# A change to a kernel

A Trainium2 kernel in raw Bass. Each change is traced through the code before it is run; then its result is given, and at the end why.

## The inputs

From the reference program:

~~~python
kernel_name = 'mk_xattn_ffn_d4_seqx_r4_8c924f'
~~~

The reference program's inputs, by name, type and shape:

~~~text
x: float32 [2, 1024, 256]
ctx_1024: float32 [2, 77, 256]
mask_BxS2_bf0: bool [2, 77]
mask_Bx1xSxS2_fk0: float32 [2, 1, 1024, 77]
L0_xattn_Wq: float32 [256, 256]
L0_xattn_bq: float32 [256]
L0_xattn_Wk: float32 [256, 256]
L0_xattn_bk: float32 [256]
L0_xattn_Wv: float32 [256, 256]
L0_xattn_bv: float32 [256]
L0_xattn_Wo: float32 [256, 256]
L0_xattn_bo: float32 [256]
L0_ffn_kernel: bfloat16 [256, 256]
L0_ffn_input_scale: float32 [1]
L0_ffn_kernel_scale: float32 [1]
L0_ffn_bias: bfloat16 [256]
L1_xattn_Wq: float32 [1024, 256]
L1_xattn_Wk: float32 [1024, 256]
L1_xattn_Wv: float32 [1024, 256]
L1_xattn_Wu: float32 [256, 1024]
L1_xattn_bu: float32 [256]
L1_xattn_qn_w: float32 [64]
L1_xattn_qn_b: float32 [64]
L1_xattn_kn_w: float32 [64]
L1_xattn_kn_b: float32 [64]
L1_ffn_router_w: float32 [8, 256]
L1_ffn_w1: float32 [8, 1024, 256]
L1_ffn_w2: float32 [8, 256, 1024]
L2_xattn_w1: float32 [256, 1024]
L2_xattn_b1: float32 [1024]
L2_xattn_w2: float32 [1024, 256]
L2_xattn_b2: float32 [256]
L2_xattn_g1: float32 [256]
L2_xattn_beta1: float32 [256]
L2_xattn_g2: float32 [256]
L2_xattn_beta2: float32 [256]
L2_xattn_g3: float32 [256]
L2_xattn_beta3: float32 [256]
L2_ffn_wg: float32 [256, 8]
L2_ffn_w1: float32 [8, 256, 512]
L2_ffn_w3: float32 [8, 256, 512]
L2_ffn_w2: float32 [8, 512, 256]
L3_xattn_Wq: float32 [256, 256]
L3_xattn_bq: float32 [256]
L3_xattn_Wk: float32 [256, 256]
L3_xattn_bk: float32 [256]
L3_xattn_Wv: float32 [256, 256]
L3_xattn_bv: float32 [256]
L3_xattn_Wo: float32 [256, 256]
L3_xattn_bo: float32 [256]
L3_ffn_clip_x: float32 [1]
L3_ffn_clip_down: float32 [1]
L3_ffn_w_gate: float32 [704, 256]
L3_ffn_w_up: float32 [704, 256]
L3_ffn_w_down: float32 [256, 704]
~~~

## The kernel

This version passes the check below. Parts that the changes do not touch are left out, as marked.

~~~python
from contextlib import ExitStack
import concourse.bass as bass
from concourse import mybir
F32 = mybir.dt.float32
F32R = mybir.dt.float32r
BF16 = mybir.dt.bfloat16
I32 = mybir.dt.int32
U8 = mybir.dt.uint8
ALU = mybir.AluOpType
ACT = mybir.ActivationFunctionType
AX = mybir.AxisListType
RMAX = bass.bass_isa.ReduceOp.max
P = 128
D = 256
KC = D // P
T = 2048
NT = T // P
B = 2
G = 4
GT = G * P
NG = NT // G
KEYS = 77
H = 16
# ... lines 24 to 27 left out
HB = BANK // KEYS
# ... lines 29 to 32 left out
WIDE = 64
# ... lines 34 to 40 left out
    def __init__(self, nc, ctx, i):
        def sb(name, shape, dt=F32):
            return ctx.enter_context(nc.sbuf_tensor("ww_" + name, shape, dt))
        self.nc, self.i = nc, i
        sem = Semaphores(nc, ctx, "ww_")
        self.wq, self.wk, self.wv = (sb(n, [P, KC, WC * P]) for n in ("wq", "wk", "wv"))
        self.wq_hi, self.wq_lo = sb("wq_hi", [P, KC, WC * P], F32R), sb("wq_lo", [P, KC, WC * P], F32R)
        self.wo, self.cols, self.bo = sb("wo", [P, WC, D]), sb("cols", [P, 4]), sb("bo", [1, D])
        self.mean = sb("mean", [P, 2, KC, H])
        self.qk_loaded, self.rest_loaded, self.chain_sem = sem("qk_loaded"), sem("rest_loaded"), sem("chain")
        self.rest = 0
# ... lines 52 to 90 left out
class WideKeys:
# ... lines 92 to 96 left out
    def __init__(self, nc, k, w):
        self.nc, self.k, self.w = nc, k, w
    def allocate(self, ctx):
        def sb(name, shape, dt=F32):
            return ctx.enter_context(self.nc.sbuf_tensor("wk_" + name, shape, dt))
        self.kbd, self.kb, self.vw = sb("kbd", [P, B, HK]), sb("kb", [P, B, HK]), sb("vw", [P, B, FC, D])
    def begin(self, ctx, sem):
        def sb(name, shape, dt=F32):
            return ctx.enter_context(self.nc.sbuf_tensor("wk_" + name, shape, dt))
# ... lines 106 to 111 left out
        self.ps = ctx.enter_context(self.nc.psum_tensor("wk_ps", [P, 2, BANK], F32))
# ... lines 113 to 165 left out
    def take(self, act, r):
# ... lines 167 to 196 left out
    def scaled_keys(self, act):
# ... lines 198 to 200 left out
        for b in range(B):
            for half in range(2):
                rows = slice(half * WIDE, (half + 1) * WIDE)
                nc.scalar.activation(self.kbd[rows, b, :].rearrange("p (c j n) -> p c j n", c=WC, j=2)[:, :, half, :],
                                     self.kt[rows, :, b * KEYS:(b + 1) * KEYS], ACT.Identity, bias=cols[rows, 1:2],
                                     scale=cols[rows, 0:1]).then_inc(self.key_ready, 1)
# ... lines 207 to 227 left out
    def scale(self, dve, j):
# ... lines 229 to 234 left out
def wide_attention(nc, k, w, keys):
    scale, width = WIDE ** -0.5, 2 * KEYS
    with ExitStack() as ctx:
        def sb(name, shape, dt=F32):
            return ctx.enter_context(nc.sbuf_tensor("L1_" + name, shape, dt))
        sem = Semaphores(nc, ctx, "L1_")
        sq = w.wv[:].rearrange("p k e -> p (k e)").rearrange("p (c n) -> p c n", c=WC)
        kbd, kb, vw = keys.kbd, keys.kb, keys.vw
        st, mv, pad = sb("st", [P, NT, 6]), sb("mv", [P, NT, 2]), sb("pad", [P, 1])
        var, rstd, tmp = sb("var", [P, NT]), sb("rstd", [P, NT]), sb("tmp", [P, NT])
# ... lines 245 to 250 left out
        mx, den = sb("mx", [P, 3, H]), sb("den", [P, 3, H])
        pT = sb("pT", [P, 2, FC, P])
        ps = ctx.enter_context(nc.psum_tensor("L1_ps", [P, 8, BANK], F32))
# ... lines 254 to 256 left out
        s_psum, s_taken, biased, max_ready, shifted = (sem("s_psum"), sem("s_taken"), sem("biased"), sem("max_ready"),
                                                       sem("shifted"))
        exp_ready, recip_ready, probs_ready = sem("exp_ready"), sem("recip_ready"), sem("probs_ready")
        pT_psum, pT_ready, out_psum, out_added = sem("pT_psum"), sem("pT_ready"), sem("out_psum"), sem("out_added")
        wide_select_ready, quarter_ready, dve_chain = sem("wide_select"), sem("quarter"), sem("dve_chain")
        next_ready = sem("next_ready")
# ... lines 263 to 290 left out
        def _(pe):
# ... lines 292 to 341 left out
            def turn_probs(n, lo, hi):
                flat = s[:, n % 3].rearrange("p h n -> p (h n)")
# ... lines 344 to 377 left out
            for n in range(NT):
                pe.wait_ge(probs_ready, n + 1)
# ... lines 380 to 399 left out
        def _(act):
            def rows_turned(t):
                r = place["row", t]
                act.wait_ge(ring_psum, r + 1)
                if t >= 2:
                    act.wait_ge(hT_lo_ready, t - 1)
                src = ring_bank(r)[:, 0:D].rearrange("p (c n) -> p c n", c=KC)
                nc.scalar.copy(hT_hi[:, t // 2 % 2, :, t % 2 * P:(t % 2 + 1) * P], src).then_inc(hT_hi_ready, 1)
                nc.scalar.copy(hT[:, t % 2], src).then_inc(ring_taken, 1)
            def part_taken(g):
                r = place["part", g]
                act.wait_ge(ring_psum, r + 1)
                if g:
                    act.wait_ge(ring_psum, place["var", g - 1] + 1)
                nc.scalar.copy(part[:], ring_bank(r)[:, 0:PAIR]).then_inc(ring_taken, 1)
            def variance_taken(g):
# ... lines 416 to 419 left out
                nc.scalar.copy(ssq[:], ring_bank(r)[:, 0:2 * H]).then_inc(ring_taken, 1)
# ... lines 421 to 426 left out
            def exponential(n):
                act.wait_ge(shifted, n + 1)
# ... lines 429 to 447 left out
            for n in range(NT):
# ... lines 449 to 467 left out
                if n + 7 < NT:
                    rows_turned(n + 7)
        @block.gpsimd
        def _(pool):
# ... lines 472 to 495 stand in the diff
            divide(0)
            shift(1)
            for n in range(NT):
# ... lines 499 to 502 left out
                if n + AHEAD < NT:
                    shift(n + AHEAD)
        @block.vector
        def _(dve):
            chain = Chain(dve, dve_chain, 0, pad[:])
            def normalise(t):
                if t >= G:
                    dve.wait_ge(ring_psum, place["row", t - G] + 1)
                nc.vector.tensor_scalar(h[:, t % G, :], k.x[:, t, :], mv[:, t, 0:1], rstd[:, t:t + 1],
                                        ALU.subtract, ALU.mult).then_inc(h_ready, 1)
            def rows_rest(t):
                dve.wait_ge(ring_taken, place["row", t] + 1)
# ... lines 515 to 517 left out
                nc.vector.tensor_tensor(hT_lo[:, t // 2 % 2, :, cs], hT[:, t % 2],
                                        hT_hi[:, t // 2 % 2, :, cs].bitcast(F32), ALU.subtract).then_inc(hT_lo_ready, 1)
            def query_scales(g):
                dve.wait_ge(ring_taken, place["var", g] + 1)
# ... lines 522 to 528 left out
            def take(n):
                dve.wait_ge(s_psum, n + 1)
                if n >= 3:
                    dve.wait_ge(pT_psum, 3 * (n - 3) + 3)
                dve.wait_ge(qrstd_ready, n // 2 + 1)
                for lo, hi in ((0, 2), (2, 3)):
                    hs = slice(lo * HB, min(hi * HB, H))
                    m = min(HB, hs.stop - hs.start)
                    by = qrstd[:, n // 2 % 2, n % 2 * H + hs.start:n % 2 * H + hs.stop].rearrange("p (b h) -> p b h", b=hi - lo)
                    nc.vector.tensor_tensor(s[:, n % 3, hs, :].rearrange("p (b h) n -> p b h n", b=hi - lo),
                                            ps[:, lo:hi, 0:m * KEYS].rearrange("p b (h n) -> p b h n", h=m),
                                            spread(by, 3, [P, hi - lo, m, KEYS]), ALU.mult).then_inc(s_taken, 1)
            def maximum(n):
                dve.wait_ge(biased, n + 1)
                nc.vector.tensor_reduce(mx[:, n % 3, :], s[:, n % 3], AX.X, ALU.max).then_inc(max_ready, 1)
            def denominators(n):
# ... lines 545 to 547 left out
                nc.vector.reciprocal(den[:, n % 3, :], den[:, n % 3, :]).then_inc(recip_ready, 1)
# ... lines 549 to 551 left out
            def next_statistics(n):
                dve.wait_ge(out_added, n + 1)
                nc.vector.bn_stats(k.st[:, n, :], k.x[:, n, :]).then_inc(next_ready, 1)
# ... lines 555 to 598 left out
            dve.wait_ge(next_ready, NT)
class Attention:
    def __init__(self, tag, wq, wk, wv, wo, bo, bq, bk, bv, mask, mask_is_bool, beside=None, constants=()):
        self.tag, self.wq, self.wk, self.wv, self.wo, self.bo = tag, wq, wk, wv, wo, bo
        self.bq, self.bk, self.bv = bq, bk, bv
        self.mask, self.mask_is_bool, self.beside = mask, mask_is_bool, beside
        self.scale, self.constants = 16 ** -0.5, constants
class Chain:
    def __init__(self, eng, sem, base=0, pad=None):
        self.eng, self.sem, self.base, self.pad, self.n = eng, sem, base, pad, 0
# ... lines 609 to 614 left out
    def wait_apart(self):
        self.wait()
        self(self.eng.memset(self.pad, 0.0))
def spread(ap, axis, shape):
    return ap.unsqueeze(axis).broadcast_to(shape)
class Semaphores:
    def __init__(self, nc, ctx, tag):
        self.nc, self.tag, self.held = nc, tag, []
        ctx.callback(self.clear)
    def __call__(self, name):
        self.held.append(self.nc.alloc_semaphore(self.tag + name))
        return self.held[-1]
    def clear(self):
        self.nc.clear_and_free_semaphores(self.held)
        self.nc.all_engine_barrier()
# ... lines 630 to 641 left out
    chain(nc.vector.scalar_tensor_tensor(out=t, in0=t, scalar=-0.703952253, in1=v, op0=ALU.mult, op1=ALU.mult))
    chain.wait()
    chain(nc.vector.scalar_tensor_tensor(out=r, in0=t, scalar=1.68191391, in1=r, op0=ALU.add, op1=ALU.mult))
# ... lines 645 to 647 left out
    chain(nc.vector.scalar_tensor_tensor(out=t, in0=t, scalar=CUBIC, in1=v, op0=ALU.mult, op1=ALU.mult))
    chain.wait()
    chain(nc.vector.scalar_tensor_tensor(out=t, in0=t, scalar=CUBIC * -10.0 / 3.0, in1=t, op0=ALU.add, op1=ALU.mult))
    chain.wait()
    chain(nc.vector.scalar_tensor_tensor(out=r, in0=t, scalar=1.875, in1=r, op0=ALU.add, op1=ALU.mult))
class Norm:
    STEPS = G + 3 + RSQRT_STEPS
    def __init__(self, nc, ctx, tag):
        def sb(name, shape):
            return ctx.enter_context(nc.sbuf_tensor(tag + name, shape, F32))
        self.nc = nc
        self.st, self.mv, self.pad = sb("st", [P, G, 6]), sb("mv", [P, G, 2]), sb("pad", [P, 1])
        self.var, self.rstd, self.tmp = sb("var", [P, G]), sb("rstd", [P, G]), sb("tmp", [P, G])
    def __call__(self, chain, source, out, done):
# ... lines 662 to 673 left out
        for u in range(G):
            nc.vector.tensor_scalar(out(u), source(u), self.mv[:, u, 0:1], self.rstd[:, u:u + 1],
                                    ALU.subtract, ALU.mult).then_inc(done, 1)
# ... lines 677 to 693 left out
def fp8_product(nc, k, i, keys):
    with ExitStack() as ctx:
        def sb(name, shape, dt=F32):
            return ctx.enter_context(nc.sbuf_tensor("f8_" + name, shape, dt))
        sem = Semaphores(nc, ctx, "f8_")
# ... lines 699 to 705 left out
        bias = sb("bias", [P, D], BF16)
        ident = sb("ident", [P, P], BF16)
        st, mv, pad = sb("st", [P, NT, 6]), sb("mv", [P, NT, 2]), sb("pad", [P, 1])
        var, rstd, tmp = sb("var", [P, NT]), sb("rstd", [P, NT]), sb("tmp", [P, NT])
# ... lines 710 to 726 left out
        def _(sp):
# ... lines 728 to 730 left out
            sp.dma_start(bias[:], i["L0_ffn_bias"].partition_broadcast(P)).then_inc(loaded, 16)
        @block.vector
        def _(dve):
# ... lines 734 to 751 left out
            def normalise(g):
                if g >= 2:
                    dve.wait_ge(hf_ready, g - 1)
                for u in range(G):
                    t = g * G + u
                    nc.vector.tensor_scalar(hb[:, g % 2, u, :], k.x[:, t, :], mv[:, t, 0:1], rstd[:, t:t + 1],
                                            ALU.subtract, ALU.mult).then_inc(hb_ready, 1)
            def biased(g):
# ... lines 760 to 796 left out
        def _(act):
            def scaled(g):
# ... lines 799 to 801 left out
                nc.scalar.activation(hf[:, g % 2], hb[:, g % 2].rearrange("p u d -> p (u d)"), ACT.Copy,
                                     scale=inverse[:, 0:1]).then_inc(hf_ready, 1)
# ... lines 804 to 870 left out
        def sb(name, shape, dt=F32):
            return ctx.enter_context(nc.sbuf_tensor(tag + name, shape, dt))
        sem = Semaphores(nc, ctx, tag)
# ... lines 874 to 876 left out
        mx = sb("rmx", [P, NT])
        den = sb("rden", [P, NT])
# ... lines 879 to 885 left out
        max_ready, shifted, exp_ready, chain_sem = sem("r_max"), sem("r_shifted"), sem("r_exp"), sem("r_chain")
# ... lines 887 to 951 left out
def top2_experts(nc, k, i):
    with ExitStack() as ctx:
        def sb(name, shape, dt=F32):
            return ctx.enter_context(nc.sbuf_tensor("t2_" + name, shape, dt))
        sem = Semaphores(nc, ctx, "t2_")
        rows = nc.dram_tensor("t2_rows", (ROWS, D), F32, kind="Internal").ap()
        total = nc.dram_tensor("t2_total", (ROWS, D), F32, kind="Internal").ap()
        ps = ctx.enter_context(nc.psum_tensor("t2_ps", [P, 8, BANK], F32))
# ... lines 960 to 1044 left out
            def turn(j):
                pe.wait_ge(gathered[j % 3], 32 * (j // 3 + 1))
                if j >= 2:
                    pe.wait_ge(hT_lo_ready, j - 1)
                for u in range(2):
                    for kc in range(KC):
                        ins = nc.tensor.transpose(ps_t(j)[:, kc, u * P:(u + 1) * P], hg[:, j % 3, u, kc * P:(kc + 1) * P],
                                                  k.ident[:])
                ins.then_inc(hT_psum, 1)
# ... lines 1054 to 1158 left out
def keep_busy(nc, out, filler, count):
    for _ in range(count):
        nc.tensor.matmul(out, filler[:, 0:P], filler[:], start=True, stop=True)
def dispatch_to_tiles(nc, k, i, ctx, sem, ps, rows, total, experts, index, slot_gate, experts_ready, index_ready,
                      rows_stored, load_weights, gather_rows):
    def sb(name, shape, dt=F32):
        return ctx.enter_context(nc.sbuf_tensor("t2d_" + name, shape, dt))
# ... lines 1166 to 1171 left out
    mx, den = sb("mx", [P, NT]), sb("den", [P, NT])
    mv = sb("mv", [P, NT, 2])
    var, rstd, tmp, pad = sb("var", [P, NT]), sb("rstd", [P, NT]), sb("tmp", [P, NT]), sb("pad", [P, 1])
    empty = sb("empty", [P, 2, D])
    before8, before, ones = sb("before8", [P, E, E]), sb("before", [P, P]), sb("ones", [P, P], BF16)
# ... lines 1177 to 1183 left out
    tiles, first, last = sb("tiles", [P, E]), sb("first", [P, E]), sb("last", [P, E])
# ... lines 1185 to 1187 left out
    own, gate = sb("own", [P, 2, NT, E]), sb("gate", [P, 2, NT])
# ... lines 1189 to 1194 left out
    logits_psum, shifted, exp_ready = sem("d_logits"), sem("d_shifted"), sem("d_exp")
# ... lines 1196 to 1257 left out
            def turn(g):
                if g >= 2:
                    pe.wait_ge(hT_ready, g - 1)
                for u in range(G):
                    t = g * G + u
                    pe.wait_ge(h_ready, t + 1)
                    for kc in range(KC):
                        ins = nc.tensor.transpose(ps[:, 2 * (g % 2) + kc, u * P:(u + 1) * P],
                                                  h[:, t, kc * P:(kc + 1) * P], k.ident[:])
                ins.then_inc(hT_psum, 1)
# ... lines 1268 to 1427 left out
BT = NT // B
# ... lines 1429 to 1432 left out
    scale = float(D) ** -0.5
    with ExitStack() as ctx:
        def sb(name, shape, dt=F32):
            return ctx.enter_context(nc.sbuf_tensor("tb_" + name, shape, dt))
        sem = Semaphores(nc, ctx, "tb_")
# ... lines 1438 to 1440 left out
        ctx_rows, after = sb("ctx_rows", [KEYS, B, D]), sb("after", [P, P])
# ... lines 1442 to 1449 left out
        st, mv, pad = sb("st", [P, 2 * DUO, 6]), sb("mv", [P, 2 * DUO, 2]), sb("pad", [P, 1])
        var, tmp = sb("var", [P, 2 * DUO]), sb("tmp", [P, 2 * DUO])
        rstd, shift = sb("rstd", [P, 4, 2, 2 * DUO]), sb("shift", [P, 4, 2, 2 * DUO])
        mx, cmx = sb("mx", [P, DUO]), sb("cmx", [P, DUO])
        nmx, cnmx = sb("nmx", [P, DUO]), sb("cnmx", [P, DUO])
        den, cden, rden = sb("den", [P, 2, DUO]), sb("cden", [P, 2, DUO]), sb("rden", [P, 2, DUO])
        ps = ctx.enter_context(nc.psum_tensor("tb_ps", [P, 8, BANK], F32))
        after_loaded, affine_loaded, rows_loaded = sem("after_loaded"), sem("affine_loaded"), sem("rows_loaded")
        turned_loaded, w1_loaded, w2_loaded = sem("turned_loaded"), sem("w1_loaded"), sem("w2_loaded")
        moments_ready, rows_ready = [sem(f"moments{m}") for m in range(4)], [sem(f"rows{m}") for m in range(4)]
# ... lines 1460 to 1464 left out
        next_ready = sem("next_ready")
# ... lines 1466 to 1901 left out
TURNS = 2
class ChoiceMarks:
    CUT = (0, 2, 8)
    def __init__(self, nc, sb, sem, place):
        self.nc, self.place = nc, place
        self.hi, self.here = sb("hi", [P, NT, E]), sb("here", [P, NT, E, CSLOTS])
        self.s0, self.s1, self.s2 = (sb(n, [P, NT * E], BF16) for n in ("s0", "s1", "s2"))
        self.eighth, self.tile_no, self.lane_no = sb("eighth", [P, CSLOTS]), sb("tile_no", [P, NT]), sb("lane_no", [P, 1])
        self.here_ready, self.scores_ready, self.lanes_ready = sem("here_ready"), sem("scores_ready"), sem("mark_lanes")
# ... lines 1911 to 1921 left out
        shape = [P, NT, n, CSLOTS]
# ... lines 1923 to 1943 left out
    def sb(name, shape, dt=F32):
        return ctx.enter_context(nc.sbuf_tensor("ct_" + name, shape, dt))
# ... lines 1946 to 1951 left out
    mx, den = sb("mx", [P, NT]), sb("den", [P, NT])
    mv = sb("mv", [P, NT, 2])
    var, rstd, tmp, pad = sb("var", [P, NT]), sb("rstd", [P, NT]), sb("tmp", [P, NT]), sb("pad", [P, 1])
    ones, before = sb("ones", [P, P]), sb("before", [P, P])
    ones_b, before_b = sb("ones_b", [P, P], BF16), sb("before_b", [P, P], BF16)
    lane_probs, hit = sb("lane_probs", [P, P]), sb("hit", [P, VALUES, P])
    apart, own = sb("apart", [P, P], I32), sb("own", [P, P], BF16)
# ... lines 1959 to 1969 left out
    logits_psum, shifted, exp_ready = sem("c_logits"), sem("c_shifted"), sem("c_exp")
    count_ready, total_ready, marks_ready, ranks_psum = sem("c_count"), sem("c_total"), sem("c_marks"), sem("c_ranks")
    probs_ready, turned_psum, thr_ready, limit_psum = sem("c_probs"), sem("c_turned"), sem("c_thr"), sem("c_limit")
# ... lines 1973 to 2011 left out
            def turn(g):
                if g >= 2:
                    pe.wait_ge(hT_ready, g - 1)
                for u in range(G):
                    t = g * G + u
                    pe.wait_ge(h_ready, t + 1)
                    for kc in range(KC):
                        ins = nc.tensor.transpose(ps[:, 2 * (g % 2) + kc, u * P:(u + 1) * P],
                                                  h[:, t, kc * P:(kc + 1) * P], k.ident[:])
                ins.then_inc(hT_psum, 1)
# ... lines 2022 to 2173 left out
def choice_experts(nc, k, i, down):
    with ExitStack() as ctx:
        def sb(name, shape, dt=F32):
            return ctx.enter_context(nc.sbuf_tensor("ch_" + name, shape, dt))
        sem = Semaphores(nc, ctx, "ch_")
        rows = nc.dram_tensor("ch_rows", (T, D), F32, kind="Internal").ap()
        total = nc.dram_tensor("ch_total", (T, D), F32, kind="Internal").ap()
        k.choice_total = total
        ps = ctx.enter_context(nc.psum_tensor("ch_ps", [P, 8, BANK], F32))
# ... lines 2183 to 2215 left out
        GROUPS = E * TURNS
# ... lines 2217 to 2225 left out
        chain_sem = sem("chain")
# ... lines 2227 to 2268 left out
        def _(pe):
# ... lines 2270 to 2278 left out
            def turn(s):
                pe.wait_ge(routed_ready, s + 1)
                pe.wait_ge(index_ready, min((s + TURNS - 1) // TURNS + 1, E))
                if s:
                    pe.wait_ge(hT_lo_ready, s)
                for u in range(G):
                    for kc in range(KC):
                        ins = nc.tensor.transpose(ps_t(kc)[:, u * P:(u + 1) * P], hg[:, s % 3, u, kc * P:(kc + 1) * P],
                                                  k.ident[:])
                ins.then_inc(hT_psum, 1)
# ... lines 2289 to 2381 left out
        def _(dve):
# ... lines 2383 to 2400 left out
            def routed(s):
                dve.wait_ge(gathered[s % 3], 16 * G * (s // 3 + 1))
                own = hg[:, s % 3]
# ... lines 2404 to 2468 left out
IC = -(-IH // P)
# ... lines 2470 to 2474 left out
class DownWeights:
    STEPS = 14
    def __init__(self, nc, i):
        self.nc, self.i = nc, i
    def allocate(self, ctx):
        nc = self.nc
        def sb(name, shape, dt=F32):
            return ctx.enter_context(nc.sbuf_tensor("qw_" + name, shape, dt))
        sem = Semaphores(nc, ctx, "qw_")
        self.wq, self.wdq = sb("wq", [P, 2, IC, D], BF16), sb("wdq", [P, KC, IH], BF16)
        self.w_scale, self.w_inv = sb("w_scale", [P, 2, IC]), sb("w_inv", [P, 2, IC])
        self.d_scale, self.d_inv = sb("d_scale", [P, KC]), sb("d_inv", [P, KC])
        self.loaded, self.down_loaded, self.cleared = sem("loaded"), sem("down_loaded"), sem("cleared")
        self.w_inv_ready, self.w_rounded, self.w_clipped = sem("w_inv"), sem("w_rounded"), sem("w_clipped")
        self.chain_sem, self.ready = sem("chain"), sem("ready")
    def begin(self, ctx):
        def sb(name, shape, dt=F32):
            return ctx.enter_context(self.nc.sbuf_tensor("qw_" + name, shape, dt))
# ... lines 2493 to 2505 left out
    def largest(self, dve, step):
# ... lines 2507 to 2509 left out
        nc.vector.tensor_reduce(self.w_scale[:, m, lo:lo + IC // 2], self.w[:, m, lo:lo + IC // 2, :], AX.X, ALU.max,
                                apply_absolute_value=True).then_inc(self.chain_sem, 1)
# ... lines 2512 to 2515 left out
    def scales(self, dve, scale, inv, after):
        nc = self.nc
        dve.wait_ge(self.chain_sem, after)
        nc.vector.tensor_scalar(scale, scale, 1.0 / QMAX, None, ALU.mult).then_inc(self.chain_sem, 1)
        dve.wait_ge(self.chain_sem, after + 1)
        nc.vector.reciprocal(inv, scale).then_inc(self.w_inv_ready, 1)
    def clip(self, dve, v, out, rounded, count):
# ... lines 2523 to 2526 left out
        nc.vector.tensor_scalar(out, v, ROUNDER, None, ALU.subtract).then_inc(self.ready, 1)
# ... lines 2528 to 2546 left out
    def round(self, act, n):
        nc = self.nc
        act.wait_ge(self.w_inv_ready, 1 if n < 2 * IC else 2)
        if n < 2 * IC:
            part = self.w[:, n // IC, n % IC, :]
            nc.scalar.activation(part, part, ACT.Copy, scale=self.w_inv[:, n // IC, n % IC:n % IC + 1], bias=ROUNDER
                                 ).then_inc(self.w_rounded, 1)
        else:
# ... lines 2555 to 2565 stand in the diff
        sem = Semaphores(nc, ctx, "q8_")
        wq, wdq, w_scale, d_scale = down.wq, down.wdq, down.w_scale, down.d_scale
# ... lines 2568 to 2576 stand in the diff
        peaks = sb("peaks", [P, IC * NG])
        hq, y = sb("hq", [P, 2, IC, GT], BF16), sb("y", [P, 2, 2, D])
        ps = ctx.enter_context(nc.psum_tensor("q8_ps", [P, 4, BANK], F32))
# ... lines 2580 to 2586 stand in the diff
        g_psum, u_psum, silu_ready, hh_ready = sem("g_psum"), sem("u_psum"), sem("silu_ready"), sem("hh_ready")
        rounded, clipped, hq_act, hq_dve = sem("rounded"), sem("clipped"), sem("hq_act"), sem("hq_dve")
        y_psum, y_taken, x_added, stored = sem("y_psum"), sem("y_taken"), sem("x_added"), sem("stored")
# ... lines 2590 to 2596 stand in the diff
                turns.append((dst[:, kc, 0:IH], [(wq[0:chunk_rows(c), m, c, kc * P:(kc + 1) * P], P, c * P, chunk_rows(c))
                                                 for c in range(IC)], IH))
        W1_TURNS = len(turns)
        x_turn = {}
        def rows_turned(g):
            x_turn[g] = len(turns)
# ... lines 2603 to 2613 stand in the diff
        def ps_u(q):
            return ps[:, 2 + q % 2, :]
        def ps_half(n):
            return ps_y[:, n % 2, :].rearrange("p (u d) -> p u d", u=2)
        @block.sync
        def _(sp):
# ... lines 2620 to 2622 left out
            for n in range(2 * NG):
                ts = slice(2 * n, 2 * n + 2)
                sp.wait_ge(x_added, n + 1)
                sp.dma_start(tokens[:, ts, :], k.x[:, ts, :]).then_inc(stored, 16)
            sp.wait_ge(stored, 16 * 2 * NG)
        @block.gpsimd
        def _(pool):
            nc.gpsimd.tensor_copy(ident[:], k.ident[:]).then_inc(ident_ready, 1)
# ... lines 2631 to 2634 left out
            for n in range(2):
                pool.wait_ge(amax_ready, n + 1)
                nc.gpsimd.partition_all_reduce(amax_all[:, n:n + 1], top[:, n:n + 1], P, RMAX).then_inc(amax_all_ready, 1)
        @block.tensor
        def _(pe):
            def turn(j):
                if j >= 2:
                    pe.wait_ge(turn_taken, j - 1)
                for src, rows, at, cols in turns[j][1]:
                    ins = nc.tensor.transpose(ps_w[0:rows, j % 2, at:at + cols], src, ident[0:cols, 0:cols])
                ins.then_inc(turn_psum, 1)
            def turn_group(g):
                pe.wait_ge(x_ready, g + 1)
                for kc in range(KC):
                    turn(x_turn[g] + kc)
            def layer1(g, c):
                q, gs = g * IC + c, slice(g * GT, (g + 1) * GT)
                if q >= 2:
                    pe.wait_ge(hh_ready, q - 1)
                for out_, wT, done in ((ps_g(q), wgT, g_psum), (ps_u(q), wuT, u_psum)):
                    for kc in range(KC):
                        ins = nc.tensor.matmul(out_, wT[:, kc, c * P:(c + 1) * P], xqT[:, kc, gs],
                                               start=(kc == 0), stop=(kc == KC - 1))
                    ins.then_inc(done, 1)
# ... lines 2659 to 2671 stand in the diff
            for g in range(NG):
                for c in range(IC):
# ... lines 2674 to 2679 stand in the diff
            pe.wait_ge(row_taken, 1)
            for n in range(2 * NG):
                g = n // 2
                pe.wait_ge(hq_act, (g + 1) * HALF_C)
                pe.wait_ge(hq_dve, (g + 1) * (IC - HALF_C))
# ... lines 2685 to 2693 left out
        def _(act):
            def take(j):
                dst, _, width = turns[j]
                act.wait_ge(turn_psum, j + 1)
                nc.scalar.copy(dst, ps_w[0:dst.shape[0], j % 2, 0:width]).then_inc(turn_taken, 1)
            def round_rows(g):
                gs = slice(g * G, (g + 1) * G)
                nc.scalar.activation(h[:, gs, :], h[:, gs, :], ACT.Copy, scale=x_inverse[:, 0:1], bias=ROUNDER
                                     ).then_inc(x_rounded, 1)
# ... lines 2703 to 2718 stand in the diff
            for kc in range(KC):
                take(x_turn[0] + kc)
            act.wait_ge(scale_ready, 1)
            for g in range(NG):
                for c in range(IC):
# ... lines 2724 to 2726 left out
                        act.wait_ge(hh_ready, q - 1)
                    nc.scalar.activation(silu[:, q % 2, :], ps_g(q), ACT.Silu, scale=w_scale[:, 0, c:c + 1]
# ... lines 2729 to 2734 stand in the diff
            act.wait_ge(x_inv_ready, 2)
            for c in range(IC):
                round_hidden(0, c)
            for g in range(NG):
                for c in range(IC):
                    if g + 1 < NG:
                        round_hidden(g + 1, c)
                    if c < HALF_C:
# ... lines 2743 to 2745 left out
                        nc.scalar.activation(hq[:, g % 2, c, :], hh[:, c, g * GT:(g + 1) * GT], ACT.Copy, bias=-ROUNDER
                                             ).then_inc(hq_act, 1)
        @block.vector
        def _(dve):
            chain = Chain(dve, chain_sem, 0, pad[:])
            def clip_rows(g):
                gs = slice(g * G, (g + 1) * G)
                dve.wait_ge(x_rounded, g + 1)
                clip_rounded(nc, chain, h[:, gs, :].rearrange("p t d -> p (t d)"),
                             hq_x[:, gs, :].rearrange("p t d -> p (t d)"))
                chain.wait()
                dve.sem_inc(x_ready, 1)
            def input_scale(n):
                dve.wait_ge(amax_all_ready, n + 1)
                dve.wait_ge(sigmoid_ready, 1)
                chain(nc.vector.scalar_tensor_tensor(out=x_scale[:, n:n + 1], in0=amax_all[:, n:n + 1], scalar=1.0 / QMAX,
                                                     in1=clip[:, n:n + 1], op0=ALU.mult, op1=ALU.mult))
# ... lines 2763 to 2778 stand in the diff
            nc.vector.tensor_copy(d_row[:], ps_y[:, 0, 0:D]).then_inc(row_taken, 1)
            dve.wait_ge(row_taken, 1)
# ... lines 2781 to 2795 left out
            nc.vector.tensor_reduce(top[:, 1:2], peaks[:], AX.X, ALU.max).then_inc(amax_ready, 1)
# ... lines 2797 to 2808 left out
            for g in range(NG):
# ... lines 2810 to 2816 left out
                for c in range(HALF_C, IC):
                    v = hh[:, c, g * GT:(g + 1) * GT]
                    dve.wait_ge(clipped, g * IC + c + 1)
                    nc.vector.tensor_scalar(hq[:, g % 2, c, :], v, ROUNDER, None, ALU.subtract).then_inc(hq_dve, 1)
# ... lines 2821 to 2828 left out
def row_statistics(nc, chain, dve, x, tiles, st, mv, var, rstd, tmp):
    for t in tiles:
        chain(nc.vector.bn_stats(st[:, t, :], x[:, t, :]))
    chain.wait_apart()
    row_moments(nc, chain, tiles, st, mv, var, rstd, tmp)
def row_moments(nc, chain, tiles, st, mv, var, rstd, tmp):
    for t in tiles:
        ins = nc.vector.bn_aggr(mv[:, t, :], st[:, t, :])
    chain(ins)
    chain.wait()
    ts = slice(tiles[0], tiles[-1] + 1)
    chain(nc.vector.tensor_scalar(var[:, ts], mv[:, ts, 1], EPS, None, ALU.add))
# ... lines 2841 to 2847 stand in the diff
            return ctx.enter_context(nc.sbuf_tensor(a.tag + name, shape, dt))
        sem = Semaphores(nc, ctx, a.tag)
# ... lines 2850 to 2860 left out
        st, mv, pad = sb("st", [P, NT, 6]), sb("mv", [P, NT, 2]), sb("pad", [P, 1])
        var, rstd, tmp = sb("var", [P, NT]), sb("rstd", [P, NT]), sb("tmp", [P, NT])
        h, hT = sb("h", [P, NT, D]), sb("hT", [P, 2, KC, GT])
        qT = sb("qT", [P, HC16, T])
        s, mx = sb("s", [P, G, H, KEYS]), sb("mx", [P, G, H])
# ... lines 2866 to 2871 left out
        ps = ctx.enter_context(nc.psum_tensor(a.tag + "ps", [P, 8, BANK], F32))
# ... lines 2873 to 2882 left out
        s_psum, s_taken, max_ready, shifted, exp_ready = (sem("s_psum"), sem("s_taken"), sem("max_ready"),
                                                          sem("shifted"), sem("exp_ready"))
# ... lines 2885 to 2887 left out
        next_ready = sem("next_ready")
# ... lines 2889 to 2908 left out
        def _(sp):
            def rows(g):
                ts = slice(g * G, (g + 1) * G)
                sp.dma_start(k.x[:, ts, :], source.rearrange("(t p) d -> p t d", p=P)[:, ts, :]).then_inc(x_loaded[g], 16)
# ... lines 2913 to 2926 left out
            if a.mask_is_bool:
                sp.dma_start(mask_u8[:], a.mask.partition_broadcast(P)).then_inc(o_loaded, 16)
            else:
                sp.dma_start(neg[:], a.mask.rearrange("(t p) n -> p t n", p=P)).then_inc(o_loaded, 16)
# ... lines 2931 to 2944 left out
        def _(pe):
# ... lines 2946 to 2999 left out
            def turn_probs(n, lo, hi):
                flat = s[:, n % G].rearrange("p h n -> p (h n)")
# ... lines 3002 to 3071 left out
        def _(act):
            def rows_turned(g):
                act.wait_ge(hT_psum, g + 1)
                if g >= 2:
                    act.wait_ge(q_psum, (g - 1) * HC16)
                nc.scalar.copy(hT[:, g % 2], ps[:, 4:6, :]).then_inc(hT_ready, 1)
            def queries_taken(g):
                for c in range(HC16):
                    act.wait_ge(q_psum, g * HC16 + c + 1)
                    nc.scalar.activation(qT[:, c, g * GT:(g + 1) * GT], ps[:, 6 + c, :], ACT.Identity,
                                         bias=bq[:, c:c + 1]).then_inc(q_ready, 1)
            def output_turned(n):
                act.wait_ge(oT_psum, n + 1)
                for c in range(HC16):
                    nc.scalar.activation(oT[:, n % 2, c, :], ps[:, 7, c * P:(c + 1) * P], ACT.Identity,
                                         bias=cols[:, 1, c:c + 1]).then_inc(oT_ready, 1)
            constants(act)
            nc.scalar.activation(touched[:], k.head_mask16[:, 0:1], ACT.Exp).then_inc(table_ready, 1)
            nc.scalar.copy(periods[:], spread(k.ident[0:KEYS, 0:KEYS], 1, [KEYS, 3, KEYS])).then_inc(periods_ready, 1)
# ... lines 3091 to 3093 left out
            def exponential(n):
                act.wait_ge(shifted, n + 1)
# ... lines 3096 to 3107 left out
            for n in range(NT):
# ... lines 3109 to 3115 left out
                nc.scalar.copy(pT[:, n % 2, 8:FC, :], ps[:, 4, 0:2 * P].rearrange("p (f t) -> p f t", f=2)
                               ).then_inc(pT_ready, 1)
                if n:
# ... lines 3119 to 3124 stand in the diff
            constants(pool)
            if first:
# ... lines 3127 to 3134 left out
            for n in range(NT):
                pool.wait_ge(h_ready, n + 1)
                pool.wait_ge(max_ready, n + 1)
                nc.gpsimd.tensor_tensor(s[:, n % G], s[:, n % G], spread(mx[:, n % G, :], 2, [P, H, KEYS]),
                                        ALU.subtract).then_inc(shifted, 1)
                nc.gpsimd.tensor_tensor(k.x[:, n, :], k.x[:, n, :], bo[:], ALU.add).then_inc(bo_added, 1)
        @block.vector
        def _(dve):
# ... lines 3143 to 3147 left out
            def normalise(tiles):
                for t in tiles:
                    nc.vector.tensor_scalar(h[:, t, :], k.x[:, t, :], mv[:, t, 0:1], rstd[:, t:t + 1],
                                            ALU.subtract, ALU.mult).then_inc(h_ready, 1)
# ... lines 3152 to 3170 left out
            if first:
# ... lines 3172 to 3174 left out
                nc.vector.tensor_scalar(k.own_key[:], k.own_key[:], a.scale, None, ALU.mult).then_inc(own_key_ready, 1)
# ... lines 3176 to 3201 left out
            def take(n):
# ... lines 3203 to 3213 left out
                if n >= G:
                    dve.wait_ge(shifted, n - G + 1)
                nc.vector.tensor_reduce(mx[:, n % G, :], s[:, n % G], AX.X, ALU.max).then_inc(max_ready, 1)
# ... lines 3217 to 3229 left out
            def next_statistics(n):
                dve.wait_ge(out_added, n + 1)
                nc.vector.bn_stats(k.st[:, n, :], k.x[:, n, :]).then_inc(next_ready, 1)
            take(0)
            normalise(range(NT - G, NT))
            take(1)
            take(2)
            for n in range(NT):
# ... lines 3238 to 3241 left out
                if n + AHEAD < NT:
                    take(n + AHEAD)
                if n >= 2 and not a.beside:
# ... lines 3245 to 3250 stand in the diff
                next_statistics(NT - 2)
            add(NT - 1)
            if a.beside:
                dve.wait_ge(out_added, NT)
            else:
                next_statistics(NT - 1)
                dve.wait_ge(next_ready, NT)
def program(nc, i, out):
    k = Shared()
    with ExitStack() as ctx:
        def sb(name, shape, dt=F32):
            return ctx.enter_context(nc.sbuf_tensor(name, shape, dt))
        k.x = sb("x", [P, NT, D])
        k.ident = sb("ident", [P, P])
# ... lines 3265 to 3270 left out
        k.st = sb("st", [P, NT, 6])
        k.own_head = sb("own_head", [P, FC, 3])
        k.own_key = sb("own_key", [P, 2])
        handed = Semaphores(nc, ctx, "handed_")
        k.x_back = [handed(f"x_back{m}") for m in range(BT // DUO)]
        constants = [
            (k.ident[:], i["ident"]), (k.ctxT[:], i["ctxT"].rearrange("(c p) n -> p c n", p=P)),
            (k.head_mask16[:], i["head_mask16"]), (k.head_select[:], i["head_select"]), (k.center[:], i["center"]),
            (k.block_mean[:], i["block_mean"]), (k.head_mask64[:], i["head_mask64"])]
        early = ctx.enter_context(ExitStack())
        middle, late = ctx.enter_context(ExitStack()), ctx.enter_context(ExitStack())
# ... lines 3282 to 3287 stand in the diff
                bv=i["L0_xattn_bv"], bo=i["L0_xattn_bo"], mask=i["mask_BxS2_bf0"], mask_is_bool=True, beside=wide,
                constants=constants), i["x"]),
            lambda: wide_keys.allocate(middle),
# ... lines 3291 to 3293 left out
            lambda: early.close(),
            lambda: top2_experts(nc, k, i),
# ... lines 3296 to 3306 stand in the diff
            stage()
def kernel(**inputs):
# ... lines 3309 to 3318 left out
    give("x", src.pop("x").reshape(T, D))
# ... lines 3320 to 3353 left out
~~~

## The check

Each version is built for the chip and then run in the instruction-level simulator with its race detector on. The run must end, and the outputs must be finite and agree with the reference within bounds. A version can fail by a data race, a semaphore race, a deadlock, NaN or inf, wrong values, a read of memory that it has not written, or a refusal by the build. The simulator fills memory that was never written with NaN and refuses most reads of bytes that still belong to an earlier tile.

## Change 1, to the kernel above

~~~diff
--- before.py
+++ after.py
@@ -472,24 +472,18 @@
             nc.gpsimd.memset(wide_select[:], 0.0).then_inc(wide_select_ready, 1)
             pool.wait_ge(wide_select_ready, 1)
             nc.gpsimd.tensor_copy(wide_select[:, :, 0:H], k.head_select[:]).then_inc(wide_select_ready, 1)
-            HALVES = (slice(0, H // 2), slice(H // 2, H))
             def add_bias(n):
                 pool.wait_ge(s_taken, 2 * n + 2)
-                for hs in HALVES:
-                    own = s[:, n % 3, hs, :].rearrange("p h n -> p (h n)")
-                    ins = nc.gpsimd.tensor_tensor(own, own, kb[:, n // BT, hs.start * KEYS:hs.stop * KEYS], ALU.add)
-                ins.then_inc(biased, 1)
-            def by_row(n, row, op):
-                for hs in HALVES:
-                    ins = nc.gpsimd.tensor_tensor(s[:, n % 3, hs, :], s[:, n % 3, hs, :],
-                                                  spread(row[:, n % 3, hs], 2, [P, H // 2, KEYS]), op)
-                return ins
+                flat = s[:, n % 3].rearrange("p h n -> p (h n)")
+                nc.gpsimd.tensor_tensor(flat, flat, kb[:, n // BT, :], ALU.add).then_inc(biased, 1)
             def shift(n):
                 pool.wait_ge(max_ready, n + 1)
-                by_row(n, mx, ALU.subtract).then_inc(shifted, 1)
+                nc.gpsimd.tensor_tensor(s[:, n % 3], s[:, n % 3], spread(mx[:, n % 3, :], 2, [P, H, KEYS]), ALU.subtract
+                                        ).then_inc(shifted, 1)
             def divide(n):
                 pool.wait_ge(recip_ready, n + 1)
-                by_row(n, den, ALU.mult).then_inc(probs_ready, 1)
+                nc.gpsimd.tensor_tensor(s[:, n % 3], s[:, n % 3], spread(den[:, n % 3, :], 2, [P, H, KEYS]), ALU.mult
+                                        ).then_inc(probs_ready, 1)
             add_bias(0)
             shift(0)
             add_bias(1)
@@ -2555,11 +2549,35 @@
             kc = n - 2 * IC
             nc.scalar.activation(self.wd[:, kc, :], self.wd[:, kc, :], ACT.Copy, scale=self.d_inv[:, kc:kc + 1], bias=ROUNDER
                                  ).then_inc(self.w_rounded, 1)
+class NormalRows:
+    GROUPS = NG - 1
+    def __init__(self, nc):
+        self.nc = nc
+    def allocate(self, ctx):
+        def sb(name, shape, dt=F32):
+            return ctx.enter_context(self.nc.sbuf_tensor("qr_" + name, shape, dt))
+        self.h, self.mv, self.peaks = sb("h", [P, NT, D]), sb("mv", [P, NT, 2]), sb("peaks", [P, NG])
+        self.var, self.rstd, self.tmp, self.shift = (sb(n, [P, NT]) for n in ("var", "rstd", "tmp", "shift"))
+        sem = Semaphores(self.nc, ctx, "qr_")
+        self.moments_ready, self.rows_ready, self.peaks_ready = sem("moments"), sem("rows"), sem("peaks")
+    def moments(self, chain, st, tiles):
+        nc, ts = self.nc, slice(tiles[0], tiles[-1] + 1)
+        row_moments(nc, chain, tiles, st, self.mv, self.var, self.rstd, self.tmp)
+        nc.vector.scalar_tensor_tensor(out=self.shift[:, ts], in0=self.mv[:, ts, 0], scalar=-1.0, in1=self.rstd[:, ts],
+                                       op0=ALU.mult, op1=ALU.mult).then_inc(self.moments_ready, 1)
+    def normalise(self, act, x, t):
+        act.wait_ge(self.moments_ready, t // G + 1)
+        self.nc.scalar.activation(self.h[:, t, :], x[:, t, :], ACT.Identity, bias=self.shift[:, t:t + 1],
+                                  scale=self.rstd[:, t:t + 1]).then_inc(self.rows_ready, 1)
+    def peak(self, g):
+        rows = self.h[:, g * G:(g + 1) * G, :].rearrange("p t d -> p (t d)")
+        self.nc.vector.tensor_reduce(self.peaks[:, g:g + 1], rows, AX.X, ALU.max, apply_absolute_value=True
+                                     ).then_inc(self.peaks_ready, 1)
 def clip_rounded(nc, chain, v, out):
     chain(nc.vector.tensor_scalar(v, v, ROUNDER - QMAX - 1.0, ROUNDER + QMAX, ALU.max, ALU.min))
     chain.wait()
     chain(nc.vector.tensor_scalar(out, v, ROUNDER, None, ALU.subtract))
-def int8_feed_forward(nc, k, i, out, down):
+def int8_feed_forward(nc, k, i, out, down, normal):
     with ExitStack() as ctx:
         def sb(name, shape, dt=F32):
             return ctx.enter_context(nc.sbuf_tensor("q8_" + name, shape, dt))
@@ -2568,9 +2586,8 @@
         d_wide, d_row, clip = sb("d_wide", [P, KC, P]), sb("d_row", [P, D]), sb("clip", [P, 2])
         wgT, wuT = sb("wgT", [P, KC, IC * P], BF16), sb("wuT", [P, KC, IC * P], BF16)
         wdT, ident = sb("wdT", [P, IC, D], BF16), sb("ident", [P, P], BF16)
-        mv, pad = sb("mv", [P, NT, 2]), sb("pad", [P, 1])
-        var, rstd, tmp, shift = sb("var", [P, NT]), sb("rstd", [P, NT]), sb("tmp", [P, NT]), sb("shift", [P, NT])
-        h, hq_x, xqT = sb("h", [P, NT, D]), sb("hq_x", [P, NT, D], BF16), sb("xqT", [P, KC, T], BF16)
+        h, pad = normal.h, sb("pad", [P, 1])
+        hq_x, xqT = sb("hq_x", [P, NT, D], BF16), sb("xqT", [P, KC, T], BF16)
         top, amax_all = sb("top", [P, 2]), sb("amax_all", [P, 2])
         x_scale, x_inverse = sb("x_scale", [P, 2]), sb("x_inverse", [P, 2])
         hh, silu = sb("hh", [P, IC, T]), sb("silu", [P, 2, GT])
@@ -2580,7 +2597,7 @@
         ps_w = ctx.enter_context(nc.psum_tensor("q8_ps_w", [P, 2, 2 * BANK], BF16))
         ps_y = ctx.enter_context(nc.psum_tensor("q8_ps_y", [P, 2, BANK], F32))
         rest_loaded, ident_ready, wide_ready, cleared = sem("rest_loaded"), sem("ident_ready"), sem("wide_ready"), sem("cleared")
-        sigmoid_ready, moments_ready, act_rows, dve_rows = sem("sigmoid"), sem("moments"), sem("act_rows"), sem("dve_rows")
+        sigmoid_ready, dve_rows = sem("sigmoid"), sem("dve_rows")
         amax_ready, amax_all_ready, x_inv_ready = sem("amax"), sem("amax_all"), sem("x_inv")
         x_rounded, x_ready = sem("x_rounded"), sem("x_ready")
         turn_psum, turn_taken, row_psum, row_taken = sem("turn_psum"), sem("turn_taken"), sem("row_psum"), sem("row_taken")
@@ -2590,7 +2607,7 @@
         chain_sem, scale_ready = sem("chain"), sem("scale_ready")
         block = ctx.enter_context(nc.Block())
         full = (IC - 1) * P
-        HALF_T, HALF_C = NT // 2, IC // 2
+        LAST_T, HALF_C = NT - G, IC // 2
         turns = []
         for m, dst in ((0, wgT), (1, wuT)):
             for kc in range(KC):
@@ -2603,11 +2620,12 @@
             for kc in range(KC):
                 turns.append((xqT[:, kc, g * GT:(g + 1) * GT],
                               [(hq_x[:, g * G + u, kc * P:(kc + 1) * P], P, u * P, P) for u in range(G)], GT))
+        rows_turned(0)
         WD_TURN = len(turns)
         for c in range(IC):
             turns.append((wdT[0:chunk_rows(c), c, :], [(wdq[:, kc, c * P:c * P + chunk_rows(c)], chunk_rows(c), kc * P, P)
                                                        for kc in range(KC)], D))
-        for g in range(NG):
+        for g in range(1, NG):
             rows_turned(g)
         def ps_g(q):
             return ps[:, q % 2, :]
@@ -2659,13 +2677,11 @@
             pe.wait_ge(ident_ready, 1)
             for j in range(W1_TURNS):
                 turn(j)
-            for c in range(IC):
-                turn(WD_TURN + c)
             pe.wait_ge(wide_ready, KC)
             for kc in range(KC):
                 ins = nc.tensor.matmul(ps_y[:, 0, kc * P:(kc + 1) * P], d_wide[:, kc, :], k.ident[:], start=True, stop=True)
             ins.then_inc(row_psum, 1)
-            keep_busy(nc, ps[:, 3, 0:2 * P], k.ident[:].bitcast(BF16), 34)
+            keep_busy(nc, ps[:, 3, 0:2 * P], k.ident[:].bitcast(BF16), 12)
             turn_group(0)
             pe.wait_ge(turn_taken, x_turn[0] + KC)
             pe.wait_ge(cleared, 3)
@@ -2674,6 +2690,9 @@
                     if g and c == 0:
                         pe.wait_ge(turn_taken, x_turn[g] + KC)
                     layer1(g, c)
+                    if g == 0 and c == 1:
+                        for m in range(IC):
+                            turn(WD_TURN + m)
                     if c == 2 and g + 1 < NG:
                         turn_group(g + 1)
             pe.wait_ge(turn_taken, WD_TURN + IC)
@@ -2703,16 +2722,14 @@
             def round_hidden(g, c):
                 v = hh[:, c, g * GT:(g + 1) * GT]
                 nc.scalar.activation(v, v, ACT.Copy, scale=x_inverse[:, 1:2], bias=ROUNDER).then_inc(rounded, 1)
-            for j in range(W1_TURNS):
-                take(j)
-            act.wait_ge(moments_ready, 1)
-            for t in range(HALF_T, NT):
-                nc.scalar.activation(h[:, t, :], k.x[:, t, :], ACT.Identity, bias=shift[:, t:t + 1], scale=rstd[:, t:t + 1]
-                                     ).then_inc(act_rows, 1)
-            for c in range(IC):
-                take(WD_TURN + c)
+            take(0)
+            take(1)
+            for t in (NT - 2, NT - 1):
+                normal.normalise(act, k.x, t)
             act.wait_ge(rest_loaded, 32)
             nc.scalar.activation(clip[:], clip[:], ACT.Sigmoid).then_inc(sigmoid_ready, 1)
+            take(2)
+            take(3)
             act.wait_ge(x_inv_ready, 1)
             round_rows(0)
             round_rows(1)
@@ -2729,6 +2746,9 @@
                                          ).then_inc(silu_ready, 1)
                     if c == 0 and g + 2 < NG:
                         round_rows(g + 2)
+                    if g == 0 and c == 1:
+                        for m in range(IC):
+                            take(WD_TURN + m)
                     if c == 3 and g + 1 < NG:
                         for kc in range(KC):
                             take(x_turn[g + 1] + kc)
@@ -2763,16 +2783,15 @@
                 chain.wait()
                 nc.vector.reciprocal(x_inverse[:, n:n + 1], x_scale[:, n:n + 1]).then_inc(x_inv_ready, 1)
             nc.vector.memset(wdT[IH - full:P, IC - 1, :], 0.0).then_inc(cleared, 1)
-            row_moments(nc, chain, range(NT), k.st, mv, var, rstd, tmp)
-            nc.vector.scalar_tensor_tensor(out=shift[:], in0=mv[:, :, 0], scalar=-1.0, in1=rstd[:],
-                                           op0=ALU.mult, op1=ALU.mult).then_inc(moments_ready, 1)
-            for t in range(HALF_T):
-                nc.vector.tensor_scalar(h[:, t, :], k.x[:, t, :], mv[:, t, 0:1], rstd[:, t:t + 1],
+            normal.moments(chain, k.st, range(LAST_T, NT))
+            for t in (LAST_T, LAST_T + 1):
+                nc.vector.tensor_scalar(h[:, t, :], k.x[:, t, :], normal.mv[:, t, 0:1], normal.rstd[:, t:t + 1],
                                         ALU.subtract, ALU.mult).then_inc(dve_rows, 1)
-            dve.wait_ge(dve_rows, HALF_T)
-            dve.wait_ge(act_rows, NT - HALF_T)
-            nc.vector.tensor_reduce(top[:, 0:1], h[:].rearrange("p t d -> p (t d)"), AX.X, ALU.max,
-                                    apply_absolute_value=True).then_inc(amax_ready, 1)
+            dve.wait_ge(dve_rows, 2)
+            dve.wait_ge(normal.rows_ready, LAST_T + 2)
+            normal.peak(NG - 1)
+            dve.wait_ge(normal.peaks_ready, NG)
+            nc.vector.tensor_reduce(top[:, 0:1], normal.peaks[:], AX.X, ALU.max).then_inc(amax_ready, 1)
             input_scale(0)
             clip_rows(0)
             dve.wait_ge(row_psum, 1)
@@ -2841,7 +2860,7 @@
     chain.wait()
     inverse_sqrt(nc, chain, var[:, ts], rstd[:, ts], tmp[:, ts])
     chain.wait()
-def narrow_attention(nc, k, a, source):
+def narrow_attention(nc, k, a, source, normal=None):
     hd = 16
     with ExitStack() as ctx:
         def sb(name, shape, dt=F32):
@@ -3119,6 +3138,9 @@
                     output_turned(n - 1)
                 if n + 2 < NT:
                     exponential(n + 2)
+                if normal and n >= G + 2 and n % G >= 2:
+                    for t in (2 * n - n // G * G - G - 4, 2 * n - n // G * G - G - 3):
+                        normal.normalise(act, k.x, t)
             output_turned(NT - 1)
         @block.gpsimd
         def _(pool):
@@ -3245,6 +3267,15 @@
                     next_statistics(n - 2)
                 if a.beside and 1 <= n <= a.beside.DVE_STEPS:
                     a.beside.centre(dve, n - 1)
+                if normal and n > G and n % G == 1:
+                    g = n // G - 1
+                    dve.wait_ge(next_ready, (g + 1) * G)
+                    chain.wait_apart()
+                    normal.moments(chain, k.st, range(g * G, (g + 1) * G))
+                if normal and n > G and n % G == 3:
+                    g = n // G - 1
+                    dve.wait_ge(normal.rows_ready, (g + 1) * G)
+                    normal.peak(g)
             divide(NT - 1)
             add(NT - 2)
             if not a.beside:
@@ -3282,6 +3313,7 @@
         down = DownWeights(nc, i)
         wide = WideWeights(nc, early, i)
         wide_keys = WideKeys(nc, k, wide)
+        normal = NormalRows(nc)
         stages = [
             lambda: narrow_attention(nc, k, Attention(
                 tag="L0_", wq=i["L0_Wq"], wk=i["L0_Wk"], wv=i["L0_Wv"], wo=i["L0_Wo"], bq=i["L0_xattn_bq"], bk=i["L0_xattn_bk"],
@@ -3296,11 +3328,12 @@
             lambda: transformer_block(nc, k, i),
             lambda: down.allocate(late),
             lambda: choice_experts(nc, k, i, down),
+            lambda: normal.allocate(late),
             lambda: narrow_attention(nc, k, Attention(
                 tag="L3_", wq=i["L3_xattn_Wq"], wk=i["L3_xattn_Wk"], wv=i["L3_xattn_Wv"], wo=i["L3_xattn_Wo"],
                 bq=i["L3_xattn_bq"], bk=i["L3_xattn_bk"], bv=i["L3_xattn_bv"], bo=i["L3_xattn_bo"],
-                mask=i["mask_Bx1xSxS2_fk0"], mask_is_bool=False), k.choice_total),
-            lambda: int8_feed_forward(nc, k, i, out, down),
+                mask=i["mask_Bx1xSxS2_fk0"], mask_is_bool=False), k.choice_total, normal),
+            lambda: int8_feed_forward(nc, k, i, out, down, normal),
             lambda: late.close(),
         ]
         for stage in stages:
~~~

### Trace

**Step 1, inventory.**
- Wide attention, Pool: the half-head pairs in `add_bias`, `shift` and `divide` become one instruction each, on `s[:, n % 3]`, `kb`, `mx`, `den`; increments `biased`, `shifted`, `probs_ready`.
- New `NormalRows`: `h`, `mv`, `peaks`, `var`, `rstd`, `tmp`, `shift`; semaphores `moments_ready`, `rows_ready`, `peaks_ready`.
- `int8_feed_forward`: takes `normal`; own `h`, `mv`, `var`, `rstd`, `tmp`, `shift` go, as do semaphores `moments_ready` and `act_rows`; `LAST_T` = 12 replaces `HALF_T`.
- `turns`: `rows_turned(0)` moves before the wd turns. PE issues the wd turns after `layer1(0, 1)`; filler goes from 34 to 12.
- ACT: takes 0, 1, then rows 14, 15, sigmoid, takes 2, 3; wd takes at g = 0, c = 1.
- DVE: moments for rows 12..15, rows 12, 13, `peak(3)`, then a reduction of `peaks`.
- `narrow_attention`: ACT normalises rows 0..11; DVE does moments and peaks for groups 0..2.
- `program`: `normal.allocate(late)` before L3.

**Step 2, Pool merge.** Does `kb[:, n // BT, :]` match `flat`? `kbd`, of the same width HK, is viewed as `(c j n)` with j = 2 and n equal to the KEYS slice. The old second half ended at 16·77 = 1232, and WC is 16·64/128 = 8, so HK = 8·2·77 = 1232. `s[:, n % 3]` is [P,16,77], and the spread of `mx` is the same shape. Previously only the last half incremented; now the sole instruction does. Counts of one per n stay. Operands are all SBUF, legal for Pool, and each core keeps to its own partitions.

**Step 3, row schedule.** ACT indices: n = 6 gives 12−4−8 = 0, 1; n = 7 gives 2, 3; n = 10 gives 20−8−8 = 4, 5; n = 11 gives 6, 7; n = 14 gives 28−12−8 = 8, 9; n = 15 gives 10, 11. Rows 0..11 are covered once. Each waits for `moments_ready` t//4+1, so 1, 2, 3.
DVE runs moments at n = 5, 9, 13 for g = 0, 1, 2, and `peak` at n = 7, 11, 15, waiting for `rows_ready` 4, 8, 12. Those values match what ACT has issued by the end of its own iterations 7, 11, 15.

**Step 4, statistics.** At n = 5, `next_statistics(3)` precedes the new block, so `next_ready` reaches 4 as waited. At n = 9 it reaches 8, at 13 it reaches 12. `wait_apart` then puts a memset between, and `row_moments` waits between dependent ops. Its last line is `chain.wait()`, which protects the `rstd` read by the `shift` instruction. The Trainium skill's VectorE page says a same-engine read-after-write needs a semaphore; each one here has it. The `Chain` object of this function stands in left-out lines; `pad` is allocated there.

**Step 5, is `k.x[:, t, :]` final when ACT reads it?** Pool adds `bo`, and DVE's residual addition follows. `next_statistics(t)` waits `out_added` t+1 before `bn_stats`; `next_ready` is waited before moments; ACT waits moments. The chain of waits orders the writes of row t before its read. No later L3 write to rows of that group is printed.

**Step 6, deadlock across ACT and DVE.** DVE at n = 15 waits for rows 10 and 11, yet `divide(NT - 1)` comes after the loop. Does ACT iteration 15 need divide(15) first? The copy into `pT[:, n % 2, 8:FC, :]` belongs to tile 15. If division acted on `s` before the transposes, this would be a cycle, already at n = 7.
The division lines are left out. Evidence on placement: ACT calls `output_turned(n - 1)` in iteration n, from `oT_psum`, with a transposed output and no scale. DVE ends with `divide(NT - 1)`, `add(NT - 2)`. Were `divide(15)` the producer of probabilities, the one-step lag of `output_turned` would be only pipelining, so that fact alone does not decide. But the printed L3 semaphores go `s_taken, max_ready, shifted, exp_ready`, and "turned" in this function means a PE transpose: `output_turned` reads a transpose of a token-major output, where a per-row, per-head division fits. Division of the product before its transpose explains both lags. Then tile 15's pT needs exp(15), issued by ACT at n = 13, and `output_turned(14)` needs divide(14), done by DVE in iteration 15 ahead of the peak.
Under that reading no cycle forms: `exponential(9)` at ACT n = 7 needs take(9). Three takes precede the loop, which suggests AHEAD = 3, so take(9) is in DVE iteration 6. The opposite reading remains a risk, because PE's order is also left out.

**Step 7, moments wait in ACT.** ACT n = 6 needs DVE n = 5, which needs `out_added` 4, that is tile 3's output, turned by ACT at n = 4. Closed by that lag of two iterations.

**Step 8, int8 counts.** `moments_ready` goes 3 → 4; rows 14, 15 wait for 14//4+1 = 4. `rows_ready` goes 12 → 14, equal to LAST_T+2. `dve_rows` 2 covers rows 12 and 13. `peaks_ready` 3 → 4 = NG before `peaks` is read. The absolute value is already taken in each peak, so the plain max is right. All 16 rows enter before `input_scale(0)`, and rounding in place waits `x_inv_ready`.

**Step 9, turn numbering.** W1 turns 0..3, x_turn[0] = 4, WD_TURN = 6. With IC as a symbol, wd uses 6..5+IC and x_turn[1] = 6+IC. PE issues 0..3, 4, 5, wd, x1; ACT takes the same order. Turn 3 needs `turn_taken` 2, given by takes 0 and 1. ACT's rows 14, 15 depend only on DVE moments; the sigmoid only on a load. Turn 6 needs 5, turn 5+IC needs 4+IC, given while ACT drains at c = 1. `layer1(0, 1)` precedes those turns and has no `hh_ready` wait, so ACT's silu for q = 1 gets its input. `turn_group(1)` needs at most `turn_taken` 5+IC, reached at ACT c = 1, before its takes at c = 3. Alternating `ps_w` banks keep ACT and PE apart.
`pe.wait_ge(turn_taken, x_turn[0] + KC)` is 6 and now covers exactly the W1 and x0 turns. `WD_TURN + IC` covers `wdT` before layer 2. The `wdT` memset is on partitions the last take does not write.

**Step 10, lifetime and space.** `late` stays open until after int8. Its semaphores are cleared after the int8 stage's `all_engine_barrier`. L3 gains about 17 KiB, yet L0 ran the same function beside `WideWeights`: 3·16 KiB f32 at KC·1024·4 = 8 KiB each is really 24 KiB, plus 16 for hi/lo and 8 for `wo`, 48 KiB in all. In int8 the buffers only move, apart from the new `peaks`.

**Step 11, weighing.** No fault is shown. The riskiest access is DVE's `peak(g)` on rows ACT writes late in its loop, closed for order by `dve.wait_ge(normal.rows_ready, (g + 1) * G)`. The remaining doubt is whether that wait can cycle through division. The forecast is a pass.

Verdict before the run: it passes the check (chance of passing: 80 in 100).

### Result

The version passed the check. It also gave the right result on a Trainium2 chip.

## Why change 1 passed

A near version deadlocked:

~~~text
DeadlockException: Deadlock detected!
simulate(): machine quiescent with 30 timeline(s) still parked — deadlock:
  core 0 I-18272: parked on SemWait { wait: SyncWait { sync_type: semaphore, id: 140, ant_name: Some("q8_x_added"), wait_mode: sem_ge_imm, wait_value: Some(1), wait_reg: None }, receive_overhead_ns: 0 }
  core 0 I-18298: parked on SemWait { wait: SyncWait { sync_type: semaphore, id: 121, ant_name: Some("q8_amax"), wait_mode: sem_ge_imm, wait_value: Some(2), wait_reg: None }, receive_overhead_ns: 35 }
[cut]
~~~

From that version to this one:

~~~diff
--- before.py
+++ after.py
@@ -2747,5 +2747,5 @@
                     if c == 0 and g + 2 < NG:
                         round_rows(g + 2)
-                    if g == 0 and c == 2:
+                    if g == 0 and c == 1:
                         for m in range(IC):
                             take(WD_TURN + m)
~~~

The likeliest place to break is the moved `wdT` transposes. PE issues `layer1(0, 1)`, then all IC calls of `turn(WD_TURN + m)`, and only then `layer1(0, 2)`. By the code, `turn(j)` waits for `turn_taken` to reach j−1. With WD_TURN = 6, turns 6 and 7 need 5 and 6, but turn 8 needs 7, so it needs `take(6)`.

ACT gives that take under `if g == 0 and c == 1`, after the silu for q = 1. The matmuls of q = 1 stand before the turns on PE, so nothing is circular.

In the near version the takes stood under `c == 2`, behind the silu that reads `ps_g(2)`. Its wait is in left-out lines, presumably on `g_psum`. PE would issue q = 2 only after turn 8, and turn 8 waited for a take behind that silu: a cycle.

The message does not name the pair. It shows waits further on: `q8_amax` for 2, which DVE raises only after reducing the hidden `peaks`, and `q8_x_added` for 1. Both fit a stop in layer 1, and the only differing line is the condition on `c`. The rule comes from the code's waits and the in-order issue of each queue. This version also gave the right result on the chip.

The trace in hindsight. The forecast was right. Step 9 decided it: the wd takes come at c = 1 and `layer1(0, 1)` precedes the turns.

Step 9 is false in "`turn_group(1)` needs at most `turn_taken` 5+IC". Its second turn is 7+IC and needs 6+IC, which the takes at c = 1 also reach. Step 10 first wrote "3·16 KiB f32"; it is 3·8 = 24 KiB, as it then corrected. Its "about 17 KiB" is 16,784 bytes, 16.4 KiB.

Step 6 rested on left-out division and PE lines and on a guess that AHEAD is 3; the pass settles its doubt about a cycle through division. Step 10's "48 KiB in all" leaves out `cols`, `bo` and `mean` of `WideWeights`, 1,296 bytes more, and its comparison with L0 does not count the `DownWeights` buffers that `late` already holds during L3; the build settles the space. Step 11 ranked `peak(g)` riskiest, while the near version broke at the takes.

To carry over. When transposes that pass through a two-deep PSUM buffer are moved into another loop, check that the draining engine takes all but the last two of them before it waits for any matmul that PE issues after them.
